# A change to a kernel

A Trainium2 kernel in raw Bass. Each change is traced through the code before it is run; then its result is given, and at the end why.

## The inputs

From the reference program:

~~~python
kernel_name = 'mk_gnn_resnorm_d2_gnn_r8_b1e5bc'
~~~

The reference program's inputs, by name, type and shape:

~~~text
x: float32 [6250, 128]
src: int32 [106250]
dst: int32 [106250]
edge_attr_64: float32 [106250, 64]
edge_weight: float32 [106250]
L0_gnn_w1: float32 [128, 128]
L0_gnn_w2: float32 [128, 128]
L0_gnn_a: float32 [1, 128]
L1_gnn_We1: float32 [64, 128]
L1_gnn_be1: float32 [128]
L1_gnn_We2: float32 [128, 128]
L1_gnn_be2: float32 [128]
L1_gnn_Wt: float32 [1, 128]
L1_gnn_bt: float32 [128]
L1_gnn_Wn1: float32 [256, 128]
L1_gnn_bn1: float32 [128]
L1_gnn_Wn2: float32 [128, 128]
L1_gnn_bn2: float32 [128]
~~~

## The kernel

This version passes the check below. Parts that the changes do not touch are left out, as marked.

~~~python
from contextlib import ExitStack
import concourse.bass as bass
from concourse import mybir
ALU = mybir.AluOpType
ACT = mybir.ActivationFunctionType
F32 = mybir.dt.float32
BF16 = mybir.dt.bfloat16
I32 = mybir.dt.int32
AX = mybir.AxisListType
P = 128
C = 128
NODES = 6250
EDGES = 106250
HEADS = 8
HC = C // HEADS
DC = HEADS + 1
EC = 64
NB = -(-NODES // P)
NCH = 7
NC = NB // NCH
QE = 512
NQ = -(-EDGES // QE)
QP = NQ // 2
TAIL = EDGES - (NQ - 1) * QE
GQ, GT = 3, 12
NG = -(-NQ // GQ)
RG = 4
LASTQ = NQ - (NG - 1) * GQ
W = 64
NP = 6400
HALO = 2
BT = GT + 2 * HALO
NO_NODE = 30000
BIG = float(2 ** 100)
EPS = 1e-5
NT = -(-EDGES // P)
UB = 4
NU = NB // UB
HR = 3
RB = 4
assert NQ // RB - 3 == NB and NU * UB + 1 == NB and NU % HR == 0 and NU % 4 == 0
assert NCH * NC == NB and 2 * QP == NQ and NQ % RB == 0
def is_int(v):
    return isinstance(v, int)
def need(eng, sem, value):
    if is_int(value) and value <= 0:
        return
    eng.wait_ge(sem, value)
def build(nc, x, src, dst, attr, ew, w1, w2, a, We1, be1, We2, be2, Wt, bt, Wn1, bn1, Wn2, bn2,
          hi_d, y_d, rel_d, scan_d, max_d, sum_d, agg_d, out):
    with ExitStack() as ctx:
        def sb(name, shape, dt=F32):
            return ctx.enter_context(nc.sbuf_tensor(name, shape, dt))
        def sem(name):
            return ctx.enter_context(nc.semaphore(name))
        T = sb("T", [P, 2 * NB, 3, C], BF16)
        acc = sb("acc", [P, 2, NP])
        L = sb("L", [P, RG, BT * HEADS])
        G = sb("G", [P, RG, GT * C])
        Dbc = sb("Dbc", [P, RG, GT * P], BF16)
        ohT = sb("ohT", [P, GQ, QE], BF16)
        oh = sb("oh", [P, GT * W])
        msg = sb("msg", [P, GT * C])
        V = sb("V", [P, GQ, QE])
        E = sb("E", [P, GQ, QE])
        Dsc = sb("Dsc", [BT, RG, P + 1])
        X16 = sb("X16", [BT, P])
        link = sb("link", [P, P + 1])
        R1 = sb("R1", [P, P])
        R2 = sb("R2", [P, P])
        R3 = sb("R3", [P, P])
        R4 = sb("R4", [P, P])
        XM = sb("XM", [P, P])
        EXT = sb("EXT", [P, P])
        EXs = sb("EXs", [P, GT, DC])
        R64 = sb("R64", [P, NQ * 4])
        IDX = sb("IDX", [P, NQ * 4], I32)
        idx = sb("idx", [P, RG, GT], I32)
        baseR = sb("baseR", [1, NQ], I32)
        tabR = sb("tabR", [1, NQ], I32)
        ident = sb("ident", [P, P])
        down = sb("down", [P, P])
        up = sb("up", [P, P])
        iotaI = sb("iotaI", [P, W], I32)
        iotaF = sb("iotaF", [P, W])
        pI = sb("pI", [P, 1], I32)
        pF = sb("pF", [P, 1])
        Aw = sb("Aw", [P, HEADS])
        cols = sb("cols", [P, 8])
        W12 = sb("W12", [P, 2 * C])
        wE1 = sb("wE1", [EC, C])
        wE2 = sb("wE2", [P, C])
        wN1 = sb("wN1", [P, 2, C])
        wN2 = sb("wN2", [P, C])
        bn1B = sb("bn1B", [P, C])
        bn2B = sb("bn2B", [P, C])
        st = sb("st", [P, NCH, 6])
        mv = sb("mv", [P, 2, NCH, 2])
        ve = sb("ve", [P, 2, NCH])
        sd = sb("sd", [P, 2, NCH])
        rs = sb("rs", [P, 2, NCH])
        nm = sb("nm", [P, 2, NCH])
        rd = sb("rd", [P, NCH, HEADS])
        TF = T[:, :, :, :].rearrange("p b k c -> p (b k c)").bitcast(F32)
        xN = TF[:, 0:NB * C].rearrange("p (b c) -> p b c", b=NB)
        xT = acc[:, 0, :]
        oh2 = acc[:, 1, 0:2 * QE]
        hjr = acc[:, 1, 2 * QE:2 * QE + 4 * UB * C].rearrange("p (r b c) -> p r b c", r=4, b=UB)
        D4i = G[0:QP, 0, 0:2 * QE].bitcast(I32).rearrange("p (k e) -> p k e", k=2)
        S4i = G[0:QP, 1, 0:2 * QE].bitcast(I32).rearrange("p (k e) -> p k e", k=2)
        D4 = G[0:QP, 2, 0:2 * QE].rearrange("p (k e) -> p k e", k=2)
        S4 = msg[0:QP, 0:2 * QE].rearrange("p (k e) -> p k e", k=2)
        DR = V[0:QP, 0:2, :]
        DS = oh2[0:QP, 0:2 * QE].rearrange("p (k e) -> p k e", k=2)
        P4i = E[0:QP, 0:2, :].bitcast(I32)
        D128 = Dbc[0:QP, 0, 0:2 * QE].rearrange("p (k e) -> p k e", k=2)
        B64i = sb("B64i", [QP, 2], I32)
        B64 = sb("B64", [QP, 2])
        front = oh[0:HALO, 0:P]
        back = oh[0:16, P:2 * P]
        hiS = G[:, 3, 0:HR * UB * C].rearrange("p (r b c) -> p r b c", r=HR, b=UB)
        share = oh[:, 0:C]
        count = link[:, 0:NB]
        unusual = sb("unusual", [1, 1], I32)
        odd = sb("odd", [P, 4])
        halves = Dbc[:, :, :].rearrange("p s e -> p (s e)").bitcast(F32)
        DSTf = halves[:, 0:4 * NQ]
        DSTi = halves[:, 4 * NQ:8 * NQ].bitcast(I32)
        DSTx = halves[:, 8 * NQ:12 * NQ].bitcast(I32)
        LG = acc[:, :, :].rearrange("p k n -> p (k n)")
        hiT, xR, oldR = G[:, 0, 0:C], G[:, 0, C:2 * C], G[:, 0, 2 * C:3 * C + DC]
        newR, R = G[:, 1, 0:C + DC], G[:, 1, 2 * C:3 * C + DC]
        Dc, same, apart = V[:, 0, 0:P], V[:, 0, P:2 * P], V[:, 0, 2 * P:3 * P]
        xRT, u3, uM, atT = V[:, 1, 0:P], V[:, 1, P:2 * P], V[:, 1, 2 * P:3 * P], V[0:EC, 1, 3 * P:4 * P]
        r1T, twT, efT, zR = V[:, 2, 0:P], V[:, 2, P:2 * P], V[:, 2, 2 * P:3 * P], V[:, 2, 3 * P:4 * P]
        LB = msg[:, 0:HEADS * P].rearrange("p (h e) -> p h e", h=HEADS)
        LM = E[:, 0:2, :].rearrange("p k e -> p (k e)").rearrange("p (h e) -> p h e", h=HEADS)
        hR, at0, ew0 = R1[:, :], R2[:, 0:EC], R3[:, :]
        mOld, mTile, mNew, less = (XM[:, i * HEADS:(i + 1) * HEADS] for i in range(4))
        ones, baseF = R4[0:1, :], oh[0:1, 0:NQ]
        X1 = TF[:, 0:NB * C].rearrange("p (b c) -> p b c", b=NB)
        T2 = TF[:, NB * C:3 * NB * C]
        CW = NCH * C
        def chunk_buffers(at):
            return [T2[:, (at + i) * CW:(at + i + 1) * CW].rearrange("p (b c) -> p b c", b=NCH) for i in range(2)]
        xc = chunk_buffers(0)
        xs = chunk_buffers(2)
        yS = chunk_buffers(4)
        x1T = T2[:, 6 * CW:7 * CW]
        T3 = T2[:, 7 * CW:2 * NB * C]
        Yb = T3[:, 0:RB * QE].rearrange("p (r c) -> p r c", r=RB)
        ewB = T3[:, RB * QE:2 * RB * QE].rearrange("p (r c) -> p r c", r=RB)
        atB = T3[:, 2 * RB * QE:2 * RB * QE + RB * 4 * EC].rearrange("p (r c) -> p r c", r=RB)
        atS = msg[0:EC, 0:QE]
        r1S = msg[:, QE:2 * QE]
        twS = G[:, 0, 0:QE]
        efS = G[:, 0, QE:2 * QE]
        zS = G[:, 1, 0:QE]
        hS = G[:, 1, QE:2 * QE]
        ohB = G[:, 2, 0:4 * W]
        accH = acc[:, 0, :]
        accD = acc[0:DC, 1, :]
        ps = [ctx.enter_context(nc.psum_tensor(f"ps{i}", [P, 512], F32)) for i in range(8)]
        s_w = sem("weights_loaded")
        s_col = sem("columns_loaded")
        s_x = [sem(f"x_loaded_{c}") for c in range(NC)]
        s_fill = sem("fills_done")
        s_e = sem("edge_lists_loaded")
        s_row = sem("base_row_loaded")
        s_own = sem("vector_steps")
        s_tab = sem("block_columns_made")
        s_c = sem("constants_made")
        s_c2 = sem("constants_step")
        s_p = sem("prologue_vector_steps")
        s_xt = sem("x_transposed")
        s_xtc = sem("x_transposed_copied")
        s_hp = sem("hi_ready")
        s_hh = sem("hj_ready")
        s_hic = sem("hi_copied")
        s_h1 = sem("hj_first_parts")
        s_hr = sem("hj_remainders")
        s_h2 = sem("hj_second_parts")
        s_h3 = sem("hj_third_parts")
        s_odd = sem("odd_blocks_copied")
        s_hw = [sem(f"hi_written_{i}") for i in range(HR)]
        s_et = sem("edge_lists_transposed")
        s_etc = sem("edge_lists_copied")
        s_sw = sem("scan_lists_written")
        s_zero = sem("accumulators_cleared")
        s_idx = sem("indices_staged")
        s_g = [[sem(f"rows_gathered_{i}_{j}") for j in range(GQ)] for i in range(RG)]
        s_db = [sem(f"block_destinations_loaded_{i}") for i in range(RG)]
        s_ds = [sem(f"scan_destinations_loaded_{i}") for i in range(RG)]
        s_ohT = sem("block_onehots_ready")
        s_u = sem("sums_ready")
        s_v = sem("scaled_sums_ready")
        s_lk = sem("leaky_ready")
        s_log = sem("logits_ready")
        s_lc = sem("logits_copied")
        s_lt = sem("logits_transposed")
        s_lx = sem("links_spread")
        s_mask = sem("links_ready")
        s_r1 = sem("first_scan_done")
        s_sh1 = sem("carry_down_ready")
        s_r2 = sem("second_scan_done")
        s_r3 = sem("third_scan_done")
        s_sh2 = sem("carry_up_ready")
        s_r4 = sem("fourth_scan_done")
        s_xm = sem("max_subtracted")
        s_exp = sem("exponentials_ready")
        s_ext = sem("exponentials_transposed")
        s_exs = sem("exponentials_copied")
        s_oh = sem("window_onehots_ready")
        s_msg = sem("messages_ready")
        s_agg = sem("aggregates_ready")
        s_acc = sem("aggregates_added")
        s_m = {n: sem("mid_" + n) for n in ("gT", "dmax", "rd", "gat", "xs", "st", "mv", "ve", "sd", "rs", "nm",
                                            "x1", "xT", "xTc", "y", "ys", "cl")}
        s_mx = [sem(f"mid_x_loaded_{i}") for i in range(2)]
        s_yw = [sem(f"y_written_{i}") for i in range(2)]
        s_gy = [sem(f"y_gathered_{i}") for i in range(RB)]
        s_at = [sem(f"attributes_loaded_{i}") for i in range(RB)]
        s_ew = [sem(f"edge_weights_loaded_{i}") for i in range(RB)]
        s_b = {n: sem("edge_" + n) for n in ("at", "atc", "h1", "r1", "ef", "tw", "efs", "z", "zs", "h", "oh",
                                             "agg", "acc", "idx", "cl")}
        s_share = sem("shares_ready")
        s_x2 = sem("shares_added")
        s_f = {n: sem("last_" + n) for n in ("o", "xs", "st", "mv", "ve", "sd", "rs", "nm", "x1")}
        s_out = [sem(f"output_written_{i}") for i in range(2)]
        s_flag = sem("edges_judged")
        s_odd_q = sem("oddities_found")
        s_odd_s = sem("oddities_summed")
        s_pre = {"ones": s_oh, "base": s_exs, "dst": s_db[0], "rows": s_db[1], "fill": s_db[2], "tables": s_ds[0]}
        s_1 = {"turn": s_g[0][0], "idx": s_ds[1], "rows": s_g[0][1], "dc": s_g[0][2], "xt": s_g[1][0],
               "dt": s_g[1][1], "xc": s_g[1][2], "u": s_u, "v": s_v, "e": s_lk, "log": s_log, "lc": s_lc,
               "apart": s_mask, "lb": s_ohT, "lt": s_lt, "lm": s_r1, "tm": s_r2, "new": s_r3,
               "stored": s_g[2][0]}
        s_2 = {"turn": s_g[2][1], "idx": s_r4, "rows": s_g[2][2], "dc": s_sh1, "dt": s_sh2, "same": s_lx,
# ... lines 239 to 248 left out
        def unit_of(unit, part, blocks):
            flat = T[:, :, :, :].rearrange("p b k c -> p b (k c)")
            if is_int(unit):
                return flat[:, 2 * UB * unit:2 * UB * unit + 2 * blocks:2, part * C:(part + 1) * C]
            return flat[:, bass.ds(2 * UB * unit, blocks, 2), part * C:(part + 1) * C]
        def passed(eng, name):
            eng.sem_inc(s_passed[name], 1)
        def quads(g):
            return LASTQ if is_int(g) and g == NG - 1 else GQ
        def run_steps(eng, step):
            for g in range(RG):
                step(g, g % RG, g // RG)
            turns = (NG - 1 - RG) // RG - 1
            with eng.Fori(0, turns) as k:
                for i in range(RG):
                    step(RG * k + RG + i, i, k + 1)
            for g in range(RG + RG * turns, NG + 2):
                step(g, g % RG, g // RG)
        def stage(g, lag):
            if is_int(g):
                return g - lag if 0 <= g - lag < NG else None
            return g - lag
        def later(q, lag):
            if is_int(q):
                return q - lag if 0 <= q - lag < NQ else None
            return q - lag
        def slot(r, k, lag):
            d = r - lag
            return d % RB, k + d // RB
        def run_edges(eng, edge):
            for q in range(2 * RB):
                edge(q, q % RB, q // RB)
            with eng.Fori(2, NQ // RB - 1) as k:
                for r in range(RB):
                    edge(k * RB + r, r, k)
            for q in range(NQ - RB, NQ + 4):
                edge(q, q % RB, q // RB)
        @block.sync
        def _(sp):
            sp.dma_start(W12[:, 0:C], w1).then_inc(s_w, 16)
            sp.dma_start(W12[:, C:2 * C], w2).then_inc(s_w, 16)
            FB = NB - 1
# ... lines 291 to 358 left out
                def step(g, s, n):
                    f = stage(g, 0)
                    if f is not None:
                        need(sp, s_ohT, GQ * (f - RG + 1))
                        cnt = quads(f) * QE
                        sp.dma_start(Dbc[:, s, 0:cnt],
                                     rel_d[bass.ds(f * (GQ * QE), cnt)].rearrange("(o e) -> o e", o=1)
                                     .to_broadcast([P, cnt])).then_inc(s_db[s], 16)
                        need(sp, s_lx, f - RG + 1)
                        passed(sp, "sp")
                        sp.dma_start(Dsc[:, s, :], bass.AP(scan_d.tensor, f * (GT * P), [[P, BT], [1, P + 1]])
                                     ).then_inc(s_ds[s], 16)
                run_steps(sp, step)
                sp.wait_ge(s_acc, 2 * NQ)
            def load_x(c):
                if c >= NC:
                    return
                need(sp, s_m["xs"], c - 1)
                b1 = min((c + 1) * NCH, FB)
                if b1 < (c + 1) * NCH:
                    sp.dma_start(xc[c % 2][0:NODES - FB * P, NCH - 1, :], x[FB * P:NODES, :]).then_inc(s_mx[c % 2], 16)
                sp.dma_start(xc[c % 2][:, 0:b1 - c * NCH, :],
                             x[c * CW:b1 * P, :].rearrange("(b p) c -> p b c", p=P)).then_inc(s_mx[c % 2], 16)
# ... lines 382 to 392 left out
                def load_tile(t, n):
                    sp.wait_ge(s_3["turn"], t + 1)
                    passed(sp, "sp")
                    sp.dma_start(at0[0:n, :], attr[bass.ds(t * P, n), :]).then_inc(s_3["at"], 16)
                    sp.dma_start(ew0[:, 0:n], ew[bass.ds(t * P, n)].rearrange("(o e) -> o e", o=1)
                                 .to_broadcast([P, n])).then_inc(s_3["ew"], 16)
# ... lines 399 to 468 left out
                def gathered(row, table, k, done):
                    pool.indirect_dma_start(out=row, out_offset=None, in_=table,
                                            in_offset=bass.IndirectOffsetOnAxis(ap=idx[:, 0, k:k + 1], axis=0)
                                            ).then_inc(done, 16)
                def scattered(row, table, done):
                    pool.indirect_dma_start(out=table, out_offset=bass.IndirectOffsetOnAxis(ap=idx[:, 0, 1:2], axis=0),
                                            in_=row, in_offset=None).then_inc(done, 16)
# ... lines 476 to 502 left out
                def step(g, s, n):
                    f = stage(g, 0)
                    if f is None:
                        return
                    pool.wait_ge(s_idx, f + 1)
                    need(pool, s_msg, f - RG + 1)
                    passed(pool, "pool")
                    for t in range(quads(f) * 4):
                        pool.indirect_dma_start(
                            out=G[:, s, t * C:(t + 1) * C], out_offset=None, in_=hi_d[:, :],
                            in_offset=bass.IndirectOffsetOnAxis(ap=idx[:, s, t:t + 1], axis=0)).then_inc(s_g[s][t // 4], 16)
# ... lines 514 to 517 left out
                def gathered(row, table, k):
                    pool.indirect_dma_start(out=row, out_offset=None, in_=table,
                                            in_offset=bass.IndirectOffsetOnAxis(ap=idx[:, 0, k:k + 1], axis=0)
                                            ).then_inc(s_3["rows"], 16)
# ... lines 522 to 535 left out
                def gather_y(q, r):
                    pool.wait_ge(s_b["idx"], q + 1)
                    need(pool, s_b["zs"], q - RB + 1)
                    passed(pool, "pool")
                    for t in range(4):
                        pool.indirect_dma_start(
                            out=Yb[:, r, t * C:(t + 1) * C], out_offset=None, in_=y_d[:, :],
                            in_offset=bass.IndirectOffsetOnAxis(ap=idx[:, r, t:t + 1], axis=0)).then_inc(s_gy[r], 16)
# ... lines 544 to 548 left out
        HJ = [ps[5], ps[0], ps[1], ps[2]]
        U = ps[0:3]
        Lp, LTp, EXp, AG = ps[3], ps[4], ps[5], ps[6:8]
        shp = EXp[:, P:P + 2]
        @block.scalar
        def _(act):
# ... lines 555 to 559 left out
            def keep_hi(unit, r, k, blocks=UB):
                act.wait_ge(s_hp, unit + 1)
                need(act, s_hw[r], 16 * k)
                act.activation(hiS[:, r, 0:blocks, :].rearrange("p b c -> p (b c)"), ps[2 + r][:, 0:blocks * C],
                               ACT.Copy).then_inc(s_hic, 1)
# ... lines 565 to 570 left out
            def stage_idx(f, s):
                cnt = quads(f) * 4
                act.activation(idx[:, s, 0:cnt], IDX[:, bass.ds(f * GT, cnt)], ACT.Copy).then_inc(s_idx, 1)
# ... lines 574 to 576 left out
            def second_part(unit, r, blocks=UB):
                act.wait_ge(s_hr, unit + 1)
                act.activation(unit_of(unit, 1, blocks), hjr[:, r, 0:blocks, :], ACT.Copy).then_inc(s_h2, 1)
            def first_part(unit, r, blocks=UB):
                act.wait_ge(s_hh, unit + 1)
                act.activation(unit_of(unit, 0, blocks), HJ[r][:, 0:blocks * C].rearrange("p (b c) -> p b c", b=blocks),
                               ACT.Copy).then_inc(s_h1, 1)
# ... lines 584 to 596 left out
                def stage_rows(t, lists, done):
                    for k, rows in enumerate(lists):
                        ins = act.activation(idx[:, 0, k:k + 1], rows[:, bass.ds(t, 1)], ACT.Copy)
                    ins.then_inc(done, 1)
# ... lines 601 to 614 left out
            with act.Else():
                def step(g, s, n):
                    f, b, p = stage(g, 0), stage(g, 1), stage(g, 2)
                    nq = quads(f) if f is not None else 0
                    def scaled(j):
                        if j >= nq:
                            return
                        act.wait_ge(s_u, f * GQ + j + 1)
                        need(act, s_lk, (f - 1) * GQ + j + 1)
                        act.activation(V[:, j, :], U[j][:, :], ACT.Copy, scale=0.3).then_inc(s_v, 1)
                    def keep(of, at, j):
                        if of is None or j >= quads(of):
                            return
                        act.wait_ge(s_log, of * GQ + j + 1)
                        logit = Lp[:, j * 32:(j + 1) * 32]
                        half = HALO * HEADS
                        if j == 0 and (not is_int(of) or of):
                            act.activation(L[:, (at - 1) % RG, BT * HEADS - half:BT * HEADS], logit[:, 0:half], ACT.Copy)
                        if j == GQ - 1:
                            act.activation(L[:, (at + 1) % RG, 0:half], logit[:, half:2 * half], ACT.Copy)
                        act.activation(L[:, at, half + j * 32:half + (j + 1) * 32], logit, ACT.Copy).then_inc(s_lc, 1)
# ... lines 636 to 658 left out
            def scale_rows(c, S, src_x, dst_x):
                act.wait_ge(S["nm"], c + 1)
                for i in range(NCH):
                    ins = act.activation(dst_x[:, i, :], src_x[:, i, :], ACT.Identity,
                                         bias=nm[:, c % 2, i:i + 1], scale=rs[:, c % 2, i:i + 1])
                ins.then_inc(S["x1"], 1)
            def deviation(c, S):
                act.wait_ge(S["ve"], c + 1)
                act.activation(sd[:, c % 2, :], ve[:, c % 2, :], ACT.Sqrt).then_inc(S["sd"], 1)
# ... lines 668 to 688 left out
                def stage_b(q, r):
                    act.activation(idx[:, r, 0:4], IDX[:, bass.ds(q * 4, 4)], ACT.Copy).then_inc(s_b["idx"], 1)
# ... lines 691 to 716 left out
        def _(dve):
            steps = [0]
            def settled(ins):
                steps[0] += 1
                ins.then_inc(s_own, 1)
                dve.wait_ge(s_own, steps[0])
# ... lines 723 to 772 left out
            def remainder(unit, r, blocks=UB):
                dve.wait_ge(s_h1, unit + 1)
                hj = HJ[r][:, 0:blocks * C].rearrange("p (b c) -> p b c", b=blocks)
                dve.tensor_tensor(hjr[:, r, 0:blocks, :], hj, unit_of(unit, 0, blocks),
                                  ALU.subtract).then_inc(s_hr, 1)
            def third_part(unit, r, blocks=UB):
                dve.wait_ge(s_h2, unit + 1)
                dve.tensor_tensor(unit_of(unit, 2, blocks), hjr[:, r, 0:blocks, :], unit_of(unit, 1, blocks),
                                  ALU.subtract).then_inc(s_h3, 1)
# ... lines 782 to 810 left out
                def spread_destination(t, S):
                    dve.wait_ge(S["turn"], t + 1)
                    dve.tensor_copy(Dc, DSTf[:, bass.ds(t, 1)].to_broadcast([P, P])).then_inc(S["dc"], 1)
                    dve.wait_ge(S["dc"], t + 1)
                    dve.wait_ge(S["dt"], t + 1)
# ... lines 816 to 855 left out
            with dve.Else():
                def block_onehot(f, s, n, j):
                    if j == 0:
                        dve.wait_ge(s_db[s], 16 * (n + 1))
                    need(dve, s_u, (f - 1) * GQ + j + 1)
                    dve.tensor_scalar(ohT[:, j, :], Dbc[:, s, j * QE:(j + 1) * QE], pF[:, 0:1], None,
                                      ALU.is_equal).then_inc(s_ohT, 1)
                for j in range(GQ):
                    block_onehot(0, 0, 0, j)
                def step(g, s, n):
# ... lines 866 to 868 left out
                    def leaky(j):
                        if j >= nq:
                            return
                        dve.wait_ge(s_v, f * GQ + j + 1)
                        need(dve, s_log, (f - 1) * GQ + j + 1)
                        dve.tensor_tensor(E[:, j, :], U[j][:, :], V[:, j, :], ALU.max).then_inc(s_lk, 1)
                    def add(j):
                        if p is None or j >= quads(p):
                            return
                        dve.wait_ge(s_agg, p * GQ + j + 1)
                        need(dve, s_acc, 2 * (p * GQ + j))
                        base = dve.value_load(baseR[0:1, bass.ds(p * GQ + j, 1)], min_val=0, max_val=NODES - 1)
                        w_ = acc[:, 0, bass.ds(base, W)]
                        dve.tensor_tensor(w_, AG[j % 2][:, 0:W], w_, ALU.add).then_inc(s_acc, 1)
                        w_ = accD[:, bass.ds(base, W)]
                        dve.tensor_tensor(w_, AG[j % 2][0:DC, W:2 * W], w_, ALU.add).then_inc(s_acc, 1)
                    def nxt(j):
                        if j < nxq:
                            block_onehot(nx, (s + 1) % RG, n + (s + 1) // RG, j)
                        if is_int(g) and g == 0:
                            dve.memset(acc[:, 1, j * NP // GQ:(j + 1) * NP // GQ], 0.0).then_inc(s_zero, 1)
# ... lines 890 to 935 left out
            def moments(c, S):
                dve.wait_ge(S["xs"], c + 1)
                for i in range(NCH):
                    ins = dve.bn_stats(st[:, i, :], xs[c % 2][:, i, :])
                ins.then_inc(S["st"], 1)
                dve.wait_ge(S["st"], c + 1)
                need(dve, S["x1"], c - 1)
                for i in range(NCH):
                    ins = dve.bn_aggr(mv[:, c % 2, i, :], st[:, i, :])
                ins.then_inc(S["mv"], 1)
                dve.wait_ge(S["mv"], c + 1)
                dve.tensor_scalar(ve[:, c % 2, :], mv[:, c % 2, :, 1], EPS, None, ALU.add).then_inc(S["ve"], 1)
            def factors(c, S):
                dve.wait_ge(S["sd"], c + 1)
                dve.reciprocal(rs[:, c % 2, :], sd[:, c % 2, :]).then_inc(S["rs"], 1)
                dve.wait_ge(S["rs"], c + 1)
                dve.scalar_tensor_tensor(out=nm[:, c % 2, :], in0=mv[:, c % 2, :, 0], scalar=-1.0,
                                         in1=rs[:, c % 2, :], op0=ALU.mult, op1=ALU.mult).then_inc(S["nm"], 1)
            BANKS = ((0, 4), (4, NCH - 4))
# ... lines 955 to 959 left out
                                      1e-30, None, ALU.max).then_inc(s_m["dmax"], 1)
                    dve.tensor_copy(count[:, c * NCH:(c + 1) * NCH],
                                    ps[6][:, 0:NCH * DC].rearrange("p (b h) -> p b h", h=DC)[:, :, 0])
                    dve.wait_ge(s_m["dmax"], c + 1)
                    dve.reciprocal(rd[:, :, :], rd[:, :, :]).then_inc(s_m["rd"], 1)
                    dve.wait_ge(s_m["rd"], c + 1)
                    need(dve, s_m["x1"], c - 1)
                    for k, (b0, n) in enumerate(BANKS):
                        ins = dve.tensor_tensor(
                            xs[c % 2][:, b0:b0 + n, :].rearrange("p b (h c) -> p (b h) c", c=HC),
                            ps[k][:, 0:n * C].rearrange("p (a c) -> p a c", c=HC),
                            rd[:, b0:b0 + n, :].rearrange("p b h -> p (b h)").unsqueeze(2)
                            .to_broadcast([P, n * HEADS, HC]), ALU.mult)
                    ins.then_inc(s_m["gat"], 1)
                    dve.wait_ge(s_m["gat"], c + 1)
                    dve.wait_ge(s_mx[c % 2], 16 * (c // 2 + 1) + 16 * (c == NC - 1))
                    dve.tensor_tensor(xs[c % 2], xs[c % 2], xc[c % 2], ALU.add).then_inc(s_m["xs"], 1)
                    moments(c, s_m)
                if c >= 2:
                    dve.wait_ge(s_m["y"], c - 1)
                    need(dve, s_yw[c % 2], 16 * ((c - 2) // 2))
                    for k, (b0, n) in enumerate(BANKS):
                        ins = dve.tensor_tensor(yS[c % 2][:, b0:b0 + n, :],
                                                ps[4 + k][:, 0:n * C].rearrange("p (b c) -> p b c", b=n),
                                                bn1B[:, :].unsqueeze(1).to_broadcast([P, n, C]), ALU.add)
                    ins.then_inc(s_m["ys"], 1)
                if c < NC:
                    factors(c, s_m)
            def add_shares(b):
                dve.tensor_scalar(share, bn2B[:, :], count[:, bass.ds(b, 1)], None,
                                  ALU.mult).then_inc(s_share, 1)
                dve.wait_ge(s_share, b + 1)
                row = X1[:, bass.ds(b, 1), :].rearrange("p b c -> p (b c)")
                dve.scalar_tensor_tensor(out=row, in0=row, scalar=2.0, in1=share, op0=ALU.mult,
                                         op1=ALU.add).then_inc(s_x2, 1)
            dve.memset(accH, 0.0).then_inc(s_m["cl"], 1)
            dve.wait_ge(s_m["cl"], 1)
            with dve.If(dve.value_load(unusual[0:1, 0:1], min_val=0, max_val=4 * P) > 0):
                with dve.Fori(0, NT) as t:
                    spread_destination(t, s_3)
                    dve.tensor_scalar(same, ps[1][:, 0:P], Dc[:, 0:1], None, ALU.is_equal).then_inc(s_3["same"], 1)
                    dve.wait_ge(s_3["t"], t + 1)
                    dve.tensor_copy(atT, ps[0][0:EC, 0:P]).then_inc(s_3["tc"], 1)
                    dve.wait_ge(s_3["ef"], t + 1)
                    dve.wait_ge(s_3["tw"], t + 1)
                    dve.scalar_tensor_tensor(out=efT, in0=ps[3][:, 0:P], scalar=cols[:, 2:3], in1=twT,
                                             op0=ALU.add, op1=ALU.mult).then_inc(s_3["efs"], 1)
                    dve.wait_ge(s_3["z"], t + 1)
                    dve.wait_ge(s_3["rows"], 32 * (t + 1))
                    dve.tensor_tensor(zR, ps[4][:, 0:C], hiT, ALU.add).then_inc(s_3["zs"], 1)
                    dve.wait_ge(s_3["sum"], t + 1)
                    dve.tensor_tensor(newR[:, 0:C], ps[5][:, 0:C], oldR[:, 0:C], ALU.add).then_inc(s_3["new"], 1)
                with dve.Fori(0, NB) as b:
                    add_shares(b)
                    dve.wait_ge(s_x2, b + 1)
                dve.wait_ge(s_3["turn"], NT + 1)
                dve.sem_inc(s_3["back"], 1)
                with dve.Fori(0, NB) as b:
                    dve.wait_ge(s_3["bt"], b + 1)
                    dve.tensor_copy(accH[:, bass.ds(b * P, P)], ps[0][:, 0:P]).then_inc(s_3["back"], 1)
            with dve.Else():
                def edge(q, r, k):
                    g4, z, e = later(q, 4), later(q, 3), later(q, 2)
                    t = later(q, 0)
                    if g4 is not None:
                        dve.wait_ge(s_b["agg"], g4 + 1)
                        need(dve, s_b["acc"], g4)
                        base = dve.value_load(baseR[0:1, bass.ds(g4, 1)], min_val=0, max_val=NODES - 1)
                        w_ = accH[:, bass.ds(base, W)]
                        dve.tensor_tensor(w_, ps[4][:, 0:W], w_, ALU.add).then_inc(s_b["acc"], 1)
                    if z is not None:
                        rr, kk = slot(r, k, 3)
                        dve.wait_ge(s_gy[rr], 64 * (kk + 1))
                        dve.wait_ge(s_b["z"], z + 1)
                        need(dve, s_b["h"], z)
                        dve.tensor_tensor(zS, ps[3][:, :], Yb[:, rr, :], ALU.add).then_inc(s_b["zs"], 1)
                        need(dve, s_b["agg"], z)
                        dve.tensor_tensor(ohB.rearrange("p (t n) -> p t n", n=W),
                                          iotaF[:, :].unsqueeze(1).to_broadcast([P, 4, W]),
                                          R64[:, bass.ds(z * 4, 4)].unsqueeze(2).to_broadcast([P, 4, W]),
                                          ALU.is_equal).then_inc(s_b["oh"], 1)
                    if e is not None:
                        dve.wait_ge(s_b["ef"], e + 1)
                        dve.wait_ge(s_b["tw"], e + 1)
                        need(dve, s_b["z"], e)
                        dve.scalar_tensor_tensor(out=efS, in0=ps[2][:, :], scalar=cols[:, 2:3], in1=twS,
                                                 op0=ALU.add, op1=ALU.mult).then_inc(s_b["efs"], 1)
                    if t is not None:
                        dve.wait_ge(s_b["at"], t + 1)
                        need(dve, s_b["h1"], t)
                        dve.tensor_copy(atS, ps[0][0:EC, :]).then_inc(s_b["atc"], 1)
                    if not is_int(q) and r == 0:
                        add_shares(k - 2)
                    if is_int(q) and q == NQ - 2:
                        dve.wait_ge(s_b["tw"], NQ - RB)
                        dve.memset(atB[:, RB - 1, :], 0.0)
                        dve.memset(ewB[:, RB - 1, :], 0.0).then_inc(s_b["cl"], 1)
                run_edges(dve, edge)
            dve.wait_ge(s_x2, NB)
            for c in range(NC + 1):
                if c < NC:
                    dve.wait_ge(s_f["o"], c + 1)
                    need(dve, s_f["x1"], c - 1)
                    for k, (b0, n) in enumerate(BANKS):
                        ins = dve.tensor_tensor(
                            xs[c % 2][:, b0:b0 + n, :].rearrange("p b c -> p (b c)"),
                            X1[:, c * NCH + b0:c * NCH + b0 + n, :].rearrange("p b c -> p (b c)"),
                            ps[2 * (c % 2) + k][:, 0:n * C], ALU.add)
                    ins.then_inc(s_f["xs"], 1)
                    moments(c, s_f)
                    factors(c, s_f)
        @block.tensor
        def _(pe):
            pe.wait_ge(s_c, 5)
            for c in range(NC):
                pe.wait_ge(s_x[c], 16 * (1 + (c == NC - 1)))
                need(pe, s_xtc, 2 * (c - 1))
                for i in range(NCH):
                    ins = pe.transpose(ps[2 * (c % 2) + i // 4][:, (i % 4) * P:(i % 4 + 1) * P],
                                       xN[:, c * NCH + i, :], ident[:, :])
                ins.then_inc(s_xt, 1)
            pe.wait_ge(s_xtc, 2 * NC)
            pe.wait_ge(s_fill, 10)
            pe.wait_ge(s_w, 32)
            def project(unit, banks, turns, half, copied, done):
                need(pe, copied, unit - turns + 1)
                for b in range(unit * UB, min((unit + 1) * UB, NB)):
                    c0 = b % UB * C
                    ins = pe.matmul(banks[unit % turns][:, c0:c0 + C], xT[:, b * C:(b + 1) * C],
                                    W12[:, half * C:(half + 1) * C], start=True, stop=True)
                ins.then_inc(done, 1)
            for u in range(NU + 1):
                project(u, ps[2:2 + HR], HR, 0, s_hic, s_hp)
            pe.wait_ge(s_odd_q, 1)
            pe.matmul(ps[5][0:1, 0:1], odd[0:QP, 3:4], iotaF[0:QP, 1:2], start=True, stop=True).then_inc(s_odd_s, 1)
            for i in range(4):
                lst, k = i // 2, i % 2
                need(pe, s_etc, i - 1)
                for j in range(4):
                    ins = pe.transpose(ps[6 + i % 2][:, j * QP:(j + 1) * QP],
                                       (S4, DR)[lst][:, k, j * P:(j + 1) * P], ident[0:QP, 0:QP])
                ins.then_inc(s_et, 1)
            pe.wait_ge(s_flag, 1)
            for u in range(NU + 1):
                if u == 3:
                    pe.wait_ge(s_hic, NU + 1)
                project(u, HJ, 4, 1, s_hr, s_hh)
            pe.wait_ge(s_hr, NU + 1)
            with pe.If(pe.value_load(unusual[0:1, 0:1], min_val=0, max_val=4 * P) > 0):
                pe.wait_ge(s_pre["ones"], 1)
                pe.wait_ge(s_pre["base"], 1)
                pe.matmul(ps[0][:, 0:NQ], ones, baseF, start=True, stop=True).then_inc(s_pre["dst"], 1)
                def turn_destination(t, S):
                    pe.wait_ge(S["dc"], t + 1)
                    passed(pe, "pe")
                    pe.transpose(ps[1][:, 0:P], Dc, ident[:, :]).then_inc(S["dt"], 1)
                with pe.Fori(0, NT) as t:
                    turn_destination(t, s_1)
                    pe.wait_ge(s_1["rows"], 48 * (t + 1))
                    passed(pe, "pe")
                    pe.transpose(ps[0][:, 0:P], xR, ident[:, :]).then_inc(s_1["xt"], 1)
                    pe.wait_ge(s_1["xc"], t + 1)
                    passed(pe, "pe")
                    pe.matmul(ps[2][:, 0:P], hiT, ident[:, :], is_transpose=True, start=True, stop=False,
                              skip_group_check=True)
                    pe.matmul(ps[2][:, 0:P], W12[:, C:2 * C], xRT, start=False, stop=True,
                              skip_group_check=True).then_inc(s_1["u"], 1)
                    pe.wait_ge(s_1["e"], t + 1)
                    passed(pe, "pe")
                    pe.matmul(ps[3][:, 0:HEADS], uM, Aw[:, :], start=True, stop=True).then_inc(s_1["log"], 1)
                    pe.wait_ge(s_1["lb"], t + 1)
                    passed(pe, "pe")
                    for h in range(HEADS):
                        ins = pe.transpose(ps[4 + h // 4][:, h % 4 * P:(h % 4 + 1) * P], LB[:, h, :], ident[:, :])
                    ins.then_inc(s_1["lt"], 1)
                with pe.Fori(0, NT) as t:
                    turn_destination(t, s_2)
                    pe.wait_ge(s_2["same"], t + 1)
                    pe.wait_ge(s_2["r"], t + 1)
                    passed(pe, "pe")
                    pe.matmul(ps[0][:, 0:C + DC], same, R, start=True, stop=True).then_inc(s_2["sum"], 1)
                with pe.Fori(0, NB) as b:
                    pe.wait_ge(s_2["loaded"], 16 * (b + 1))
                    passed(pe, "pe")
                    pe.transpose(ps[0][:, 0:P], oldR[:, 0:C], ident[:, :])
                    pe.matmul(ps[1][0:DC, 0:P], oldR[:, C:C + DC], ident[:, :], start=True, stop=True
                              ).then_inc(s_2["t"], 1)
                pe.wait_ge(s_2["back"], NB + 1)
            with pe.Else():
                def step(g, s, n):
                    f, b, p = stage(g, 0), stage(g, 1), stage(g, 2)
                    nq = quads(f) if f is not None else 0
                    def sums(j, of=None, lj=0):
                        if j >= nq:
                            logits(of, lj)
                            return
                        lone = of is None or lj >= quads(of)
                        if not lone:
                            pe.wait_ge(s_lk, of * GQ + lj + 1)
                            need(pe, s_lc, of * GQ + lj)
                        pe.wait_ge(s_g[s][j], 64 * (n + 1))
                        q = f * GQ + j
                        pe.wait_ge(s_ohT, q + 1)
                        need(pe, s_lk, (f - 1) * GQ + j + 1)
                        col = pe.value_load(tabR[0:1, bass.ds(q, 1)], min_val=0, max_val=(2 * NB - 1) * 3 * C)
                        for i in range(4):
                            t = 4 * j + i
                            pe.matmul(U[j][:, i * P:(i + 1) * P], G[:, s, t * C:(t + 1) * C], ident[:, :],
                                      is_transpose=True, start=(i == 0), stop=False, skip_group_check=True)
                            if not lone:
                                ins = logit(lj, i)
                        if not lone:
                            ins.then_inc(s_log, 1)
                        for part in range(3):
                            ins = pe.matmul(U[j][:, :], flatT[:, bass.ds(col + part * C, C)], ohT[:, j, :],
                                            start=False, stop=(part == 2), skip_group_check=True)
                        ins.then_inc(s_u, 1)
                    def logit(j, i):
                        c0 = j * 32 + i * HEADS
                        return pe.matmul(Lp[:, c0:c0 + HEADS], E[:, j, i * P:(i + 1) * P], Aw[:, :],
                                         start=True, stop=True)
                    def logits(of, j):
                        if of is None or j >= quads(of):
                            return
                        pe.wait_ge(s_lk, of * GQ + j + 1)
                        need(pe, s_lc, of * GQ + j)
                        for i in range(4):
                            ins = logit(j, i)
                        ins.then_inc(s_log, 1)
                    def aggregate(j):
                        if p is None or j >= quads(p):
                            return
                        if j == 0:
                            pe.wait_ge(s_oh, p + 1)
                            pe.wait_ge(s_msg, p + 1)
                            pe.wait_ge(s_exs, p + 1)
                        need(pe, s_acc, 2 * (p * GQ + j - (j > 0)))
                        for i in range(4):
                            t = 4 * j + i
                            pe.matmul(AG[j % 2][:, 0:W], msg[:, t * C:(t + 1) * C], oh[:, t * W:(t + 1) * W],
                                      start=(i == 0), stop=(i == 3))
                        for i in range(4):
                            t = 4 * j + i
                            ins = pe.matmul(AG[j % 2][0:DC, W:2 * W], EXs[:, t, :],
                                            oh[:, t * W:(t + 1) * W], start=(i == 0), stop=(i == 3))
                        ins.then_inc(s_agg, 1)
                    sums(0, b, 2)
                    if p is not None:
                        pe.wait_ge(s_exp, p + 1)
                        need(pe, s_msg, p)
                        pe.transpose(EXp[:, 0:P], EXT[:, :], ident[:, :]).then_inc(s_ext, 1)
                    bs, bn_ = (s - 1) % RG, n + (s - 1) // RG
                    if b is not None:
                        pe.wait_ge(s_ds[bs], 16 * (bn_ + 1))
                        need(pe, s_xm, b)
                        pe.matmul(LTp[:, P:2 * P + 1], X16[:, :], Dsc[:, bs, :], start=True, stop=True).then_inc(s_lx, 1)
                    sums(1)
                    logits(f, 0)
                    sums(2)
                    if b is not None:
                        last = is_int(b) and b == NG - 1
                        pe.wait_ge(s_lc, NQ if last else (b + 1) * GQ + 1)
                        pe.wait_ge(s_mask, b + 1)
                        pe.transpose(LTp[:, 0:P], L[:, bs, :], ident[:, :]).then_inc(s_lt, 1)
                    aggregate(0)
                    if b is not None:
                        pe.wait_ge(s_r1, b + 1)
                        need(pe, s_msg, b)
                        pe.matmul(shp[:, 0:1], down[:, :], R1[:, P - 1:P], start=True, stop=True).then_inc(s_sh1, 1)
                    logits(f, 1)
                    aggregate(1)
                    if b is not None:
                        pe.wait_ge(s_r3, b + 1)
                        pe.matmul(shp[:, 1:2], up[:, :], R3[:, 0:1], start=True, stop=True).then_inc(s_sh2, 1)
                    aggregate(2)
                pe.wait_ge(s_tab, 1)
                pe.wait_ge(s_odd, 96)
                flatT = T[:, :, :, :].rearrange("p b k c -> p (b k c)")
                run_steps(pe, step)
                pe.wait_ge(s_acc, 2 * NQ)
            def bank(first, i):
                return ps[first + i // 4][:, (i % 4) * P:(i % 4 + 1) * P]
            for c in range(NC + 2):
                if c < NC:
                    need(pe, s_m["gat"], c)
                    for i in range(NCH):
                        n0 = (c * NCH + i) * P
                        pe.transpose(bank(0, i), accH[:, n0:n0 + P], ident[:, :])
                        ins = pe.transpose(ps[6][:, i * DC:(i + 1) * DC], accD[:, n0:n0 + P], ident[0:DC, 0:DC])
                    ins.then_inc(s_m["gT"], 1)
                if c >= 2:
                    pe.wait_ge(s_m["xTc"], 2 * (c - 1))
                    need(pe, s_m["ys"], c - 2)
                    for i in range(NCH):
                        ins = pe.matmul(bank(4, i), x1T[:, i * C:(i + 1) * C], wN1[:, 0, :], start=True, stop=True)
                    ins.then_inc(s_m["y"], 1)
                if 1 <= c <= NC:
                    pe.wait_ge(s_m["x1"], c)
                    need(pe, s_m["xTc"], 2 * (c - 1))
                    for i in range(NCH):
                        ins = pe.transpose(bank(2, i), X1[:, (c - 1) * NCH + i, :], ident[:, :])
                    ins.then_inc(s_m["xT"], 1)
            with pe.If(pe.value_load(unusual[0:1, 0:1], min_val=0, max_val=4 * P) > 0):
                with pe.Fori(0, NT) as t:
                    turn_destination(t, s_3)
                    pe.wait_ge(s_3["at"], 16 * (t + 1))
                    passed(pe, "pe")
                    pe.transpose(ps[0][0:EC, 0:P], at0, ident[:, :]).then_inc(s_3["t"], 1)
                    pe.wait_ge(s_3["tc"], t + 1)
                    passed(pe, "pe")
                    pe.matmul(ps[2][:, 0:P], wE1[:, :], atT, start=True, stop=True).then_inc(s_3["h1"], 1)
                    pe.wait_ge(s_3["r1"], t + 1)
                    passed(pe, "pe")
                    pe.matmul(ps[3][:, 0:P], wE2[:, :], r1T, start=True, stop=True).then_inc(s_3["ef"], 1)
                    pe.wait_ge(s_3["efs"], t + 1)
                    passed(pe, "pe")
                    pe.matmul(ps[4][:, 0:C], efT, wN1[:, 1, :], start=True, stop=True).then_inc(s_3["z"], 1)
                    pe.wait_ge(s_3["same"], t + 1)
                    pe.wait_ge(s_3["h"], t + 1)
                    passed(pe, "pe")
                    pe.matmul(ps[5][:, 0:C], same, hR, start=True, stop=True).then_inc(s_3["sum"], 1)
                with pe.Fori(0, NB) as b:
                    pe.wait_ge(s_3["loaded"], 16 * (b + 1))
                    passed(pe, "pe")
                    pe.transpose(ps[0][:, 0:P], oldR[:, 0:C], ident[:, :]).then_inc(s_3["bt"], 1)
                pe.wait_ge(s_3["back"], NB + 1)
            with pe.Else():
                def edge(q, r, k):
                    g4, z, e, h, t = (later(q, lag) for lag in (4, 3, 2, 1, 0))
                    if g4 is not None:
                        pe.wait_ge(s_b["h"], g4 + 1)
                        pe.wait_ge(s_b["oh"], g4 + 1)
                        need(pe, s_b["acc"], g4)
                        for i in range(4):
                            ins = pe.matmul(ps[4][:, 0:W], hS[:, i * C:(i + 1) * C], ohB[:, i * W:(i + 1) * W],
                                            start=(i == 0), stop=(i == 3))
                        ins.then_inc(s_b["agg"], 1)
                    if z is not None:
                        pe.wait_ge(s_b["efs"], z + 1)
                        need(pe, s_b["zs"], z)
                        for i in range(4):
                            ins = pe.matmul(ps[3][:, i * C:(i + 1) * C], efS[:, i * P:(i + 1) * P], wN1[:, 1, :],
                                            start=True, stop=True)
                        ins.then_inc(s_b["z"], 1)
                    if e is not None:
                        pe.wait_ge(s_b["r1"], e + 1)
                        need(pe, s_b["efs"], e)
                        pe.matmul(ps[2][:, :], wE2[:, :], r1S, start=True, stop=True).then_inc(s_b["ef"], 1)
                    if h is not None:
                        pe.wait_ge(s_b["atc"], h + 1)
                        need(pe, s_b["r1"], h)
                        pe.matmul(ps[1][:, :], wE1[:, :], atS, start=True, stop=True).then_inc(s_b["h1"], 1)
                    if t is not None:
                        last = is_int(t) and t == NQ - 1
                        pe.wait_ge(s_at[r], 16 * (k + 1) + 16 * last)
                        need(pe, s_b["atc"], t)
                        passed(pe, "pe")
                        for i in range(4):
                            ins = pe.transpose(ps[0][0:EC, i * P:(i + 1) * P], atB[:, r, i * EC:(i + 1) * EC],
                                               ident[:, :])
                        ins.then_inc(s_b["at"], 1)
                run_edges(pe, edge)
                pe.wait_ge(s_b["acc"], NQ)
            for c in range(NC):
                need(pe, s_f["xs"], c - 1)
                for i in range(NCH):
                    n0 = (c * NCH + i) * P
                    ins = pe.matmul(bank(2 * (c % 2), i), accH[:, n0:n0 + P], wN2[:, :], start=True, stop=True)
                ins.then_inc(s_f["o"], 1)
_INS = ["x", "src", "dst", "edge_attr_64", "edge_weight", "L0_gnn_w1", "L0_gnn_w2", "L0_gnn_a", "L1_gnn_We1",
        "L1_gnn_be1", "L1_gnn_We2", "L1_gnn_be2", "L1_gnn_Wt", "L1_gnn_bt", "L1_gnn_Wn1", "L1_gnn_bn1",
        "L1_gnn_Wn2", "L1_gnn_bn2"]
def kernel(**inputs):
    import numpy as np
    import concourse.bacc as bacc
    from concourse.bass_utils import run_bass_kernel_spmd as run
    nc = bacc.Bacc("TRN2", target_bir_lowering=False, num_devices=1)
    arrays, args = {}, []
    for name in _INS:
        v = np.ascontiguousarray(inputs[name])
        arrays[f"in_{name}"] = v
        args.append(nc.dram_tensor(f"in_{name}", v.shape, mybir.dt.from_np(v.dtype), kind="ExternalInput").ap())
    hi_d = nc.dram_tensor("hi_rows", (NB * P, C), F32, kind="Internal").ap()
    y_d = nc.dram_tensor("y_rows", (NB * P, C), F32, kind="Internal").ap()
    rel_d = nc.dram_tensor("block_destinations", (NQ * QE,), BF16, kind="Internal").ap()
    scan_d = nc.dram_tensor("scan_destinations", (HALO * P + NQ * QE + 16 * P,), F32, kind="Internal").ap()
    out = nc.dram_tensor("out", (NODES, C), F32, kind="ExternalOutput").ap()
    max_d = nc.dram_tensor("segment_maxima", (NB * P, HEADS), F32, kind="Internal").ap()
    sum_d = nc.dram_tensor("attention_sums", (NB * P, C + DC), F32, kind="Internal").ap()
    agg_d = nc.dram_tensor("message_sums", (NB * P, C), F32, kind="Internal").ap()
    build(nc, *args, hi_d, y_d, rel_d, scan_d, max_d, sum_d, agg_d, out)
    r = run(nc, [arrays], core_ids=[0])
    return r.results[0]["out"]
~~~

## The check

Each version is built for the chip and then run in the instruction-level simulator with its race detector on. The run must end, and the outputs must be finite and agree with the reference within bounds. A version can fail by a data race, a semaphore race, a deadlock, NaN or inf, wrong values, a read of memory that it has not written, or a refusal by the build. The simulator fills memory that was never written with NaN and refuses most reads of bytes that still belong to an earlier tile.

## Change 1, to the kernel above

~~~diff
--- before.py
+++ after.py
@@ -35,6 +35,7 @@
 EPS = 1e-5
 NT = -(-EDGES // P)
 UB = 4
+KEEP = 2
 NU = NB // UB
 HR = 3
 RB = 4
@@ -1157,10 +1158,13 @@
                         if not lone:
                             pe.wait_ge(s_lk, of * GQ + lj + 1)
                             need(pe, s_lc, of * GQ + lj)
+                        need(pe, s_lk, (f - 1) * GQ + j + 1)
+                        for _ in range(KEEP):
+                            pe.matmul(U[j][:, :], flatT[:, 0:C], flatT[:, 0:512], start=True, stop=True,
+                                      skip_group_check=True)
                         pe.wait_ge(s_g[s][j], 64 * (n + 1))
                         q = f * GQ + j
                         pe.wait_ge(s_ohT, q + 1)
-                        need(pe, s_lk, (f - 1) * GQ + j + 1)
                         col = pe.value_load(tabR[0:1, bass.ds(q, 1)], min_val=0, max_val=(2 * NB - 1) * 3 * C)
                         for i in range(4):
                             t = 4 * j + i
~~~

### Trace

1. Hunk 1 adds `KEEP = 2`, a Python constant. Hunk 2, in the tensor engine's `sums(j, of, lj)`, moves `need(pe, s_lk, (f - 1) * GQ + j + 1)` above the `s_g` and `s_ohT` waits. After it come two matmuls into `U[j][:, :]` (ps[0], ps[1] or ps[2], the full 512 fp32 columns), with stationary `flatT[:, 0:C]` and moving `flatT[:, 0:512]`. They carry no semaphore increment.

2. Numbers: NQ = 208, GQ = 3, NG = 70, LASTQ = 1, NB = 49. `KEEP` collides with no printed name; the scalar engine's `keep` is spelled differently.

3. Operands: both inputs are bf16 in SBUF on 128 partitions, stationary 128 columns, moving 512 columns, output 2048 bytes fp32, exactly one bank. `flatT` is bound in the same branch before `run_steps(pe, step)`, so the closure finds it at call time. Legal.

4. Are the bytes of `flatT[:, 0:512]` written? A block of T is 3*128 = 384 columns, so the slice is block 0, parts 0 to 2, plus block 1, part 0. Block 0 comes from `first_part`, `second_part` and `third_part` of unit 0, since `unit_of` takes even blocks. Block 1 is an odd block, filled by the copies behind `s_odd`. Before any step the tensor engine runs `pe.wait_ge(s_odd, 96)`; the copies themselves are left out.

5. Does the new read lose an ordering by preceding the `s_ohT` wait, an increment from the vector engine that also wrote part 2? The odd-block copies must read all three parts of the even blocks as source, so their completion follows `s_h3` if they are ordered with `third_part`; those lines are left out. In the printed lines `s_hr >= NU + 1` covers part 0 through `s_h1`, and the `s_odd` wait is the gate placed for T as a whole. No printed line makes `s_ohT` the guard of T. The remaining doubt is small.

6. Values: T holds finite splits of projected rows. Products land in a PSUM bank that is overwritten later, so no NaN source appears.

7. Could the dummies overwrite a bank still being read, at f = 0? `need` gets j - 2 for j = 0..2, at most 0, so there is no wait. Earlier users of ps[0..2] are the x transposes (`s_xtc, 2 * NC` waited), ps[2] of the hi projection (`s_hic, NU + 1` waited), and HJ banks. The readers of HJ are `first_part` and `remainder`; `pe.wait_ge(s_hr, NU + 1)` follows both, because each remainder waits on `s_h1`. Closed.

8. Trip f = 1: j = 0 waits s_lk >= 1, j = 1 waits >= 2, j = 2 waits >= 3. `leaky(j)` increments `s_lk` on reading `U[j]`, after `s_v`, which `scaled(j)` increments on its read of `U[j]`. Both readers of the old sums are done before the dummy writes. Middle f = 30, j = 1: needs 87 + 2 = 89, which is quad 88's read of U[1]. Last f = 69 has one quad: j = 0 needs 205, while j = 1 and 2 return early. Steps g = 70 and 71 have f None, nq = 0, and issue no dummies.

9. Does moving the wait close a cycle? `sums(0, b, 2)` has already waited s_lk >= 3f, which includes (f-1)*3 + 1 to 3. No increment lies between the old and new positions, so the set of waits before the next signal is unchanged. No deadlock.

10. Accumulation: each dummy sets the written bits over the bank. Next comes the transpose i = 0 with `start=(i == 0)`, and the Trainium skill's PSUM page says a first matmul clears the bits over the whole 2 KiB bank and its written quadrants. Transposes 1 to 3 then find clear bits and overwrite; the three parts accumulate on top. Matmuls complete in program order by its TensorE page, so the dummy data cannot land late.

11. Does any consumer see dummy data? `scaled` waits `s_u >= f*GQ + j + 1`, incremented only on the last part's matmul. The new instructions add no increment, so every count stands. The logit matmuls use ps[3], the aggregates ps[6] and ps[7], the scan ps[4] and ps[5]; none touches U.

12. Later overwriting of T: X1 and the chunk buffers alias it. The printed `load_x` belongs after sync's `s_acc` wait for 2*NQ, and writes of X1 need `s_m["nm"]`, which follows the tensor engine's later `gT`. The dummies precede both on that engine.

13. Weighing: the riskiest access is the first dummy write and T read at f = 0, closed by `s_hr, NU + 1` for PSUM and `s_odd, 96` for T. In later trips the moved `s_lk` wait guards the bank, and `start=(i == 0)` erases the effect. The forecast is a pass with unchanged output.

Verdict before the run: it passes the check (chance of passing: 94 in 100).

### Result

The version passed the check. It also gave the right result on a Trainium2 chip.

## Why change 1 passed

A near version failed with a data race:

~~~text
PsumBankConflict: PSUM bank conflict (core 0): Activation READ(ps3) and the earlier PE WRITE(ps3) both use PSUM bank 3, partitions 0-31, and nothing orders them: the earlier instruction is PE instruction #198 and engine Activation is only synchronized with PE instructions through #188.
Prior Instruction I-5825 :  PE Matmult out=[dt.float32@ps3_set+128:[[512, 128], [1, 384]]] in=[dt.bfloat16@T_set:[[37632, 128], [1, 384]], dt.bfloat16@T_set:[[37632, 128], [1, 128]]] start_tensor_calc=True stop_tensor_calc=True tile_size=(128, 128) tile_position=(0, 0) 
[cut]
~~~

From that version to this one:

~~~diff
--- before.py
+++ after.py
@@ -36,5 +36,5 @@
 NT = -(-EDGES // P)
 UB = 4
-KEEP = 3
+KEEP = 2
 NU = NB // UB
 HR = 3
@@ -1159,8 +1159,11 @@
                             pe.wait_ge(s_lk, of * GQ + lj + 1)
                             need(pe, s_lc, of * GQ + lj)
+                        need(pe, s_lk, (f - 1) * GQ + j + 1)
+                        for _ in range(KEEP):
+                            pe.matmul(U[j][:, :], flatT[:, 0:C], flatT[:, 0:512], start=True, stop=True,
+                                      skip_group_check=True)
                         pe.wait_ge(s_g[s][j], 64 * (n + 1))
                         q = f * GQ + j
                         pe.wait_ge(s_ohT, q + 1)
-                        need(pe, s_lk, (f - 1) * GQ + j + 1)
                         col = pe.value_load(tabR[0:1, bass.ds(q, 1)], min_val=0, max_val=(2 * NB - 1) * 3 * C)
                         for i in range(4):
@@ -1176,7 +1179,4 @@
                                             start=False, stop=(part == 2), skip_group_check=True)
                         ins.then_inc(s_u, 1)
-                        for _ in range(KEEP):
-                            pe.matmul(Lp[:, P:512], flatT[:, 0:C], flatT[:, 0:512 - P], start=True, stop=True,
-                                      skip_group_check=True)
                     def logit(j, i):
                         c0 = j * 32 + i * HEADS
~~~

The easiest place to break is the dummy write into `U[j][:, :]`, a whole bank that the scalar engine reads in `scaled` and the vector engine in `leaky`. `need(pe, s_lk, (f - 1) * GQ + j + 1)` now stands before it. `leaky` raises `s_lk` on its own read of `U[j]`, and only after `s_v`, so both readers are done. `sums(0, b, 2)` has by then already waited for s_lk >= 3f, which covers all three banks. At f = 0, `pe.wait_ge(s_hr, NU + 1)` covers the earlier readers. The real sums then begin with `start=(i == 0)`, which clears the bank's bits and drops the dummy data.

The near version wrote `Lp[:, P:512]` in ps[3], after the `s_u` increment. `keep` reads `Lp` on the scalar engine once `s_log` is raised, and that happens before those dummies. No `s_lc` wait stood between the logits and the dummies. The message names this: Activation READ(ps3) against a PE write at `ps3_set+128`, with nothing ordering them. The logits fill only columns 0 to 95, so columns did not overlap. The deciding rule, in the message and on the skill's PSUM page, is that engines must be ordered per bank and 32-partition quadrant.

The trace in hindsight. The forecast was right. Steps 7, 8 and 9 decided it: j - 2 is at most 0 at f = 0, the waits are 1, 2, 3 at f = 1, then 89 and 205, and 3f is already met by `sums(0, b, 2)`. Step 10 closed the values. Step 5 left a doubt about all three parts of T behind `s_odd`, whose copies are left out; the race-detected run raised no fault there. Step 6 assumed finite rows in T and step 12 leaned on left-out lines for the order from `gT` to `s_m["nm"]`; the pass fits both.

To carry over. When matmuls with discarded results are added, check that every other engine's reads of the target PSUM bank, in any columns, are behind a wait ahead of them, and that the next real group opens with `start` true.
